# A change to a kernel

A Trainium2 kernel in Tile for eight cores. Each change is traced through the code before it is run; then its result is given, and at the end why.

## The inputs

From the reference program:

~~~python
kernel_name = 'mk_perceiver_d1_seqx_r2_7d2ef6'
~~~

The reference program's inputs, by name, type and shape, before any split over the cores:

~~~text
x: bfloat16 [8, 64, 512]
ctx_768: bfloat16 [8, 1601, 384]
L0_xattn_Wq: bfloat16 [512, 512]
L0_xattn_bq: bfloat16 [512]
L0_xattn_Wk: bfloat16 [512, 384]
L0_xattn_bk: bfloat16 [512]
L0_xattn_Wv: bfloat16 [512, 384]
L0_xattn_bv: bfloat16 [512]
L0_xattn_Wo: bfloat16 [512, 512]
L0_xattn_bo: bfloat16 [512]
L0_attn_Wq: bfloat16 [512, 512]
L0_attn_bq: bfloat16 [512]
L0_attn_Wk: bfloat16 [512, 512]
L0_attn_bk: bfloat16 [512]
L0_attn_Wv: bfloat16 [512, 512]
L0_attn_bv: bfloat16 [512]
L0_attn_Wo: bfloat16 [512, 512]
L0_attn_bo: bfloat16 [512]
L0_ffn_Wg: bfloat16 [8, 512]
L0_ffn_We: bfloat16 [8, 512, 512]
L0_ffn_be: bfloat16 [8, 512]
~~~

## The kernel

This version passes the check below.

~~~python
import concourse.bass as bass
import concourse.tile as tile
from concourse import mybir
from concourse.masks import make_identity
BF = mybir.dt.bfloat16
F32 = mybir.dt.float32
I32 = mybir.dt.int32
A = mybir.AluOpType
AF = mybir.ActivationFunctionType
PE = mybir.EngineType.PE
AX = mybir.AxisListType
NKV, D, T = 1601, 512, 64
SCALE = 1.0 / float(32.0 ** 0.5)
NT = 13
REM = NKV - 128 * (NT - 1)
CH = [0, 256, 768, 1280, 1536, NKV]
CORES = ("core_a", "core_b", "hbm")
def input_shard_spec():
    return {"x": (CORES, None, None), "ctx_768": (CORES, None, None)}
def msz(jt):
    return 128 if jt < NT - 1 else REM
def kernel(tc, ins, outs):
    nc = tc.nc
    out = outs[0]
    x, ctx = ins["x"], ins["ctx_768"]
    mm = nc.tensor.matmul
    def acc(o, l, r, start=False, stop=False, **kw):
        mm(o, l, r, start=start, stop=stop, skip_group_check=True, **kw)
    with (
        tc.sbuf_pool(name="const", bufs=1) as cp,
        tc.sbuf_pool(name="small", bufs=1) as sp,
        tc.sbuf_pool(name="pt", bufs=7) as ptp,
        tc.psum_pool(name="psO", bufs=1) as psO,
        tc.psum_pool(name="psK", bufs=2) as psK,
    ):
        nc.scalar.preload_act_table_set("natural_log_exp_and_others")
        warm = cp.tile([128, 512], BF, name="warm")
        nc.vector.memset(warm[:], 0.0)
        ident = cp.tile([128, 128], BF, name="ident")
        make_identity(nc, ident[:])
        xP = cp.tile([128, 256], BF, name="xP")
        for h in range(2):
            nc.gpsimd.dma_start(out=xP[64 * h:64 * h + 64, :], in_=x[0, :, 256 * h:256 * h + 256])
        rows = cp.tile([1, 512], BF, name="rows")
        bvr = cp.tile([128, 512], BF, name="bvr")
        nc.gpsimd.dma_start(out=rows[0:1, :], in_=ins["L0_xattn_bk"][:].unsqueeze(0))
        bqr = cp.tile([128, 256], BF, name="bqr")
        nc.vector.memset(bqr[:], 0.0)
        wkT = cp.tile([128, 3, 512], BF, name="wkT")
        wvT = cp.tile([128, 3, 512], BF, name="wvT")
        wqT = cp.tile([128, 4, 512], BF, name="wqT")
        ctxT = cp.tile([128, 3, 1616], BF, name="ctxT")
        wkn = cp.tile([128, 4, 384], BF, name="wkn")
        for q in range(2):
            nc.sync.dma_start(out=wkn[:, 2 * q:2 * q + 2, :],
                              in_=ins["L0_xattn_Wk"][256 * q:256 * q + 256, :].rearrange("(m p) c -> p m c", p=128))
        def ctx_load(c):
            hi = CH[c + 1] if c < 3 else 1600
            nc.sync.dma_start_transpose(out=ctxT[:, :, CH[c]:hi], in_=ctx[0, CH[c]:hi, :])
        ctx_load(0)
        ctx_load(1)
        nc.sync.dma_start_transpose(out=wqT[:], in_=ins["L0_xattn_Wq"][:, :])
        nc.sync.dma_start_transpose(out=wvT[:], in_=ins["L0_xattn_Wv"][:, :])
        ctx_load(2)
        ctx_load(3)
        w = {}
        for k in ["L0_xattn_Wo", "L0_attn_Wk", "L0_attn_Wv", "L0_attn_Wq", "L0_attn_Wo"]:
            w[k] = cp.tile([128, 4, 512], BF, name=k)
            nc.sync.dma_start_transpose(out=w[k][:], in_=ins[k][:, :])
        weT = []
        for e in range(8):
            t = cp.tile([128, 4, 512], BF, name=f"weT{e}")
            nc.sync.dma_start_transpose(out=t[:], in_=ins["L0_ffn_We"][e, :, :])
            weT.append(t)
        sel = cp.tile([128, 2, 64], BF, name="sel")
        nc.gpsimd.tensor_tensor(sel[:], ident[:, 0:2].unsqueeze(2).broadcast_to([128, 2, 64]),
                                ident[:, 2:3].unsqueeze(2).broadcast_to([128, 2, 64]), op=A.add)
        ones = cp.tile([128, 128], BF, name="ones")
        nc.vector.memset(ones[:], 1.0)
        eps = cp.tile([128, 1], F32, name="eps")
        nc.vector.memset(eps[:], 1e-5)
        mone = cp.tile([128, 1], F32, name="mone")
        nc.vector.memset(mone[:], -1.0)
        ez = cp.tile([128, 1], F32, name="ez")
        nc.vector.memset(ez[:], 1e-6)
        prow = cp.tile([128, 4, 256], BF, name="prow")
        nc.vector.memset(prow[:], 0.0)
        nc.vector.memset(prow[0:3, 1, :], 1.0)
        rowq = cp.tile([2, 512], BF, name="rowq")
        nc.vector.memset(rowq[:], 1.0)
        be = cp.tile([128, 512], BF, name="be")
        nc.gpsimd.memset(be[:], 0.0)
        cwT = cp.tile([128, 64], BF, name="cwT")
        cws = cp.tile([128, 128], BF, name="cws")
        nc.gpsimd.memset(cws[:], 0.0)
        wg = cp.tile([8, 512], BF, name="wg")
        nc.gpsimd.dma_start(out=bqr[0:2, :], in_=ins["L0_xattn_bq"][:].rearrange("(h c) -> h c", h=2))
        nc.gpsimd.dma_start(out=bvr[:], in_=ins["L0_xattn_bv"][:].partition_broadcast(128))
        with nc.allow_non_contiguous_dma("one row of ctx"):
            for k in range(3):
                nc.gpsimd.dma_start(
                    out=ctxT[:, k, 1600:1601],
                    in_=ctx[0, 1600:1601, 128 * k:128 * k + 128].rearrange("o p -> p o"),
                )
        V = cp.tile([128, NT, 512], BF, name="V")
        for i, k in enumerate(["L0_xattn_bo", "L0_attn_bk", "L0_attn_bv", "L0_attn_bo"]):
            nc.gpsimd.dma_start(out=prow[0:2, i, :], in_=ins[k][:].rearrange("(h c) -> h c", h=2))
        nc.gpsimd.dma_start(out=rowq[0:1, :], in_=ins["L0_attn_bq"][:].unsqueeze(0))
        nc.gpsimd.dma_start(out=be[0:8, :], in_=ins["L0_ffn_be"][:, :])
        nc.gpsimd.dma_start(out=wg[:], in_=ins["L0_ffn_Wg"][:, :])
        nc.gpsimd.memset(cwT[64:128, :], 0.0)
        vo = cp.tile([128, 8, 2, 32], BF, name="vo")
        nc.gpsimd.memset(vo[:, :, 1, :], 1.0)
        KT = cp.tile([128, 4, NKV], BF, name="KT")
        qT = cp.tile([128, 4, 64], BF, name="qT")
        bT = cp.tile([128, 4], F32, name="bT")
        wgT = cp.tile([128, 4, 8], BF, name="wgT")
        fin = cp.tile([128, 256], BF, name="fin")
        flag = cp.tile([1, 1], I32, name="flag")
        def filler(dst, n, cols=128):
            for _ in range(n):
                acc(dst, warm[:, 0:128], warm[:, 0:cols], start=True, stop=True)
        def stats(src):
            st = sp.tile([128, 2, 6], F32, name="st")
            nc.vector.bn_stats(st[:, 0, :], src)
            nc.vector.tensor_copy(st[0:64, 1, :], st[64:128, 0, :])
            nc.vector.tensor_copy(st[64:128, 1, :], st[0:64, 0, :])
            mv = sp.tile([128, 2], F32, name="mv")
            nc.vector.bn_aggr(mv[:], st[:])
            rs = sp.tile([128, 1], F32, name="rs")
            lv = sp.tile([128, 1], F32, name="lv")
            nc.scalar.activation(lv[:], mv[:, 1:2], AF.Ln, bias=eps[:], scale=1.0)
            nc.scalar.activation(rs[:], lv[:], AF.Exp, scale=-0.5)
            return mv, rs, lv
        def turn(tp, xn):
            for c in range(2):
                nc.tensor.transpose(tp[:, c, :, :], xn[:, 128 * c:128 * c + 128], ident[:])
        def ktiles(xT):
            return [xT[:, kt % 2, kt // 2, :] for kt in range(4)]
        def centred(src, mv, name):
            xc = sp.tile([128, src.shape[-1]], BF, name=name)
            nc.vector.tensor_scalar(xc[:], src, mv[:, 0:1], None, op0=A.subtract)
            return xc
        def diagonal(rs):
            dg = sp.tile([128, 128], BF, name="dg")
            nc.vector.tensor_scalar_mul(dg[:], ident[:], rs[:])
            return dg
        def turn_scaled(xc, dg, dst):
            for c in range(2):
                mm(dst[c][:], xc[:, 128 * c:128 * c + 128], dg[:], start=True, stop=True)
            xT = sp.tile([128, 2, 2, 64], BF, name="xT")
            nc.vector.tensor_copy(xT[:, 0].rearrange("p h s -> p (h s)"), dst[0][:])
            nc.scalar.copy(xT[:, 1].rearrange("p h s -> p (h s)"), dst[1][:])
            return xT
        turn_of = [0]
        def proj_tile(shape):
            turn_of[0] += 1
            return psO.tile(shape, F32, name="O1") if turn_of[0] % 3 == 0 else psK.tile(shape, F32, name="kp")
        def kproj(c, ms, act=False, pool=None, mid=None):
            n = CH[c + 1] - CH[c]
            shape = [128, len(ms), 512 // len(ms)]
            ps = pool.tile(shape, F32, name="kp") if pool else proj_tile(shape)
            for q, m in enumerate(ms):
                for k in range(3):
                    mm(ps[:, q, 0:n], wkT[:, k, 128 * m:128 * m + 128], ctxT[:, k, CH[c]:CH[c] + n], start=(k == 0), stop=(k == 2))
            if mid is not None:
                mid()
            dst = KT[:, ms[0]:ms[-1] + 1, CH[c]:CH[c] + n]
            if act:
                nc.scalar.activation(dst[:, 0], ps[:, 0, 0:n], AF.Identity, bias=bT[:, ms[0]:ms[0] + 1], scale=1.0)
            elif len(ms) == 1:
                nc.vector.tensor_scalar_add(dst[:, 0], ps[:, 0, 0:n], bT[:, ms[0]:ms[0] + 1])
            else:
                nc.vector.tensor_tensor(dst, ps[:, :, 0:n], bT[:, ms[0]:ms[-1] + 1].unsqueeze(2).broadcast_to([128, len(ms), n]), op=A.add)
        def vproj(jt):
            n = msz(jt)
            ps = proj_tile([128, 512])
            for k in range(3):
                mm(ps[0:n, :], ctxT[:, k, 128 * jt:128 * jt + n], wvT[:, k, :], start=(k == 0), stop=(k == 2))
            nc.vector.tensor_tensor(V[0:n, jt, :], ps[0:n, :], bvr[0:n, :], op=A.add)
        PT = {}
        PP, PS = {}, {}
        def pair_sum(g):
            PS[g] = cp.tile([128, 4, 256], BF, name=f"ps{g}")
            nc.vector.tensor_tensor(PS[g][:], PP[g][:, 0], PP[g][:, 1], op=A.add)
        def scores(g, pool):
            jts = [jt for jt in (2 * g, 2 * g + 1) if jt < NT]
            s = pool.tile([128, 4, 2, 256], F32, name="s")
            p = ptp.tile([128, 2, 4, 256], BF, name="p")
            for half, jt in enumerate(jts):
                n = msz(jt)
                for m in range(4):
                    for b in range(4):
                        mm(s[0:n, b, half, 64 * m:64 * m + 64], KT[32 * b:32 * b + 32, m, 128 * jt:128 * jt + n],
                           qT[32 * b:32 * b + 32, m, :], start=True, stop=True, tile_position=(32 * b, 0))
                PT[jt] = p[0:n, half]
            for half, jt in enumerate(jts):
                n = msz(jt)
                step = 256 if jt < NT - 1 else 128
                for c in range(0, 256, step):
                    nc.scalar.activation(p[0:n, half, :, c:c + step], s[0:n, :, half, c:c + step], AF.Exp, scale=SCALE)
            PP[g] = p
        def pv(O, jt, b, m, p):
            acc(O[32 * b:32 * b + 32, 64 * m:64 * m + 64], V[0:msz(jt), jt, 128 * m + 32 * b:128 * m + 32 * b + 32], p,
                start=(jt == 0 and m == 0), stop=(jt == NT - 1), tile_position=(0, 32 * b))
        def den(Z, jt, b, m0, m1, p, start):
            acc(Z[32 * b:32 * b + 32, 64 * m0:64 * m1], ones[0:msz(jt), 0:32], p,
                start=start, stop=(jt == NT - 1), tile_position=(0, 32 * b))
        def residual():
            R = psK.tile([128, 256], F32, name="kp")
            acc(R[:], ident[:], xP[:], start=True)
            acc(R[:], sel[:], prow[:, 0, :])
            return R
        def recip_den(Z):
            ld = sp.tile([128, 256], F32, name="ld")
            rd = [sp.tile([128, 128], F32, name=f"rd{c}") for c in range(2)]
            nc.scalar.activation(ld[:], Z[:], AF.Ln)
            for c in range(2):
                nc.scalar.activation(rd[c][:], ld[:, 128 * c:128 * c + 128], AF.Exp, scale=-1.0)
            return ld, rd
        def normalise(O, rd):
            ob = sp.tile([128, 256], BF, name="ob")
            for c in range(2):
                sl = slice(128 * c, 128 * c + 128)
                nc.vector.tensor_tensor(ob[:, sl], O[:, sl], rd[c][:], op=A.mult)
            return ob
        def tail(R, ob, ld, sc, psY, check):
            woT = w["L0_xattn_Wo"]
            for m in range(4):
                for h in range(2):
                    acc(R[64 * h:64 * h + 64, :], ob[:, 64 * m:64 * m + 64], woT[:, m, 256 * h:256 * h + 256], stop=(m == 3))
            Kp = psO.tile([128, 256], F32, name="O0")
            Vp = psO.tile([128, 256], F32, name="O1")
            Qp = [psY.tile([128, 2, 64], F32, name="y2"), psK.tile([128, 2, 64], F32, name="kp")]
            acc(Kp[:], sel[:], prow[:, 1, :], start=True)
            acc(Vp[:], sel[:], prow[:, 2, :], start=True)
            for g in range(4):
                acc(Qp[g // 2][:, g % 2, :], rowq[0:2, 128 * g:128 * g + 128], ones[0:2, 0:64], start=(g % 2 == 0))
            filler(sc[:, 0:128], 14)
            mv, rs, lv = stats(R[:])
            xc = centred(R[:], mv, "xc")
            xT = ktiles(turn_scaled(xc, diagonal(rs), [psY.tile([128, 128], F32, name=f"y{c}") for c in range(2)]))
            acc(R[:], sel[:], prow[:, 3, :])
            wq2, wk2, wv2, wo2 = (w["L0_attn_" + k] for k in ("Wq", "Wk", "Wv", "Wo"))
            for k in (0, 2, 1, 3):
                for h in range(2):
                    acc(Kp[64 * h:64 * h + 64, :], xT[k], wk2[:, k, 256 * h:256 * h + 256], stop=(k == 3))
            for k in range(4):
                for h in range(2):
                    acc(Vp[64 * h:64 * h + 64, :], xT[k], wv2[:, k, 256 * h:256 * h + 256], stop=(k == 3))
            for g in range(4):
                for k in range(4):
                    acc(Qp[g // 2][:, g % 2, :], wq2[:, k, 128 * g:128 * g + 128], xT[k], stop=(k == 3))
            ek = sp.tile([128, 256], F32, name="ek")
            eq = sp.tile([128, 256], F32, name="eq")
            okm = sp.tile([128, 1], F32, name="okm")
            okb = sp.tile([128, 1], BF, name="okb")
            if check:
                nc.vector.tensor_reduce(okm[:], ld[:], axis=AX.X, op=A.max, apply_absolute_value=True)
                nc.vector.tensor_scalar(okb[:], okm[:], 46.0, None, op0=A.is_le)
            phk = sp.tile([128, 256], BF, name="phk")
            phq = sp.tile([128, 256], BF, name="phq")
            nc.scalar.activation(ek[:], Kp[:], AF.Exp, bias=mone[:], scale=1.0)
            nc.scalar.copy(vo[:, :, 0, :], Vp[:].rearrange("p (g e) -> p g e", e=32))
            nc.vector.scalar_tensor_tensor(phk[:], ek[:], 1.0, Kp[:], op0=A.min, op1=A.max)
            for c in range(2):
                sl = slice(128 * c, 128 * c + 128)
                nc.scalar.activation(eq[:, sl], Qp[c][:].rearrange("p g s -> p (g s)"), AF.Exp, bias=mone[:], scale=1.0)
            kv = [psY.tile([128, 2, 64], F32, name=f"y{h}") for h in range(2)]
            for g in range(2):
                for b in range(4):
                    for h in range(2):
                        mm(kv[h][32 * b:32 * b + 32, g, :], phk[64 * h:64 * h + 64, 128 * g + 32 * b:128 * g + 32 * b + 32],
                           vo[64 * h:64 * h + 64, 4 * g + b, :, :], start=True, stop=True, tile_position=(64 * h, 32 * b))
            kvs = [sp.tile([128, 2, 64], BF, name=f"kvs{h}") for h in range(2)]
            for c in range(2):
                nc.scalar.copy(kvs[c][:], kv[c][:])
            for c in range(2):
                sl = slice(128 * c, 128 * c + 128)
                nc.vector.scalar_tensor_tensor(phq[:, sl], eq[:, sl], 1.0, Qp[c][:].rearrange("p g s -> p (g s)"), op0=A.min, op1=A.max)
            filler(sc[:, 0:128], 8)
            dnp = [psO.tile([128, 2, 64], F32, name="O0"), psY.tile([128, 2, 64], F32, name="y0")]
            nmp = psO.tile([128, 256], F32, name="O1")
            for n in (1, 0):
                for g in range(4):
                    dst = dnp[g // 2][:, g % 2, :] if n else nmp[:, 64 * g:64 * g + 64]
                    for b in range(4):
                        sl = slice(32 * b, 32 * b + 32)
                        mm(dst[sl], kvs[g // 2][sl, g % 2, 32 * n:32 * n + 32],
                           phq[sl, 64 * g:64 * g + 64], start=True, stop=True, tile_position=(32 * b, 32 * b))
            if check:
                okp = psY.tile([1, 1], F32, name="y1")
                mm(okp[:], ones[:, 0:1], okb[:], start=True, stop=True)
            dn = sp.tile([128, 256], F32, name="dn")
            o2 = sp.tile([128, 256], BF, name="o2")
            half = [slice(128 * c, 128 * c + 128) for c in range(2)]
            for c in range(2):
                nc.scalar.activation(dn[:, half[c]], dnp[c][:].rearrange("p g s -> p (g s)"), AF.Ln, bias=ez[:], scale=1.0)
            for c in range(2):
                nc.scalar.activation(dn[:, half[c]], dn[:, half[c]], AF.Exp, scale=-1.0)
                nc.vector.tensor_tensor(o2[:, half[c]], nmp[:, half[c]], dn[:, half[c]], op=A.mult)
            if check:
                nc.vector.tensor_copy(flag[:], okp[:])
            filler(sc[:, 0:128], 12)
            for k in range(4):
                for h in range(2):
                    acc(R[64 * h:64 * h + 64, :], o2[:, 64 * k:64 * k + 64], wo2[:, k, 256 * h:256 * h + 256], stop=(k == 3))
            Y = {}
            for es, tag in (((0, 1), "y0"), ((2, 3), "y1")):
                yt = psY.tile([128, 2, 256], F32, name=tag)
                for q, e in enumerate(es):
                    Y[e] = yt[:, q, :]
            sc2 = psO.tile([128, 512], F32, name="O0")
            good = nc.values_load(flag[0:1, 0:1], min_val=0, max_val=128) if check else None
            filler(sc2[:, 0:128], 13)
            mv, rs, lv = stats(R[:])
            xh = [centred(R[:, half[c]], mv, f"xh{c}") for c in range(2)]
            xl = sp.tile([128, 256], BF, name="xl")
            for c in range(2):
                nc.vector.scalar_tensor_tensor(xl[:, half[c]], R[:, half[c]], mv[:, 0:1], xh[c][:], op0=A.subtract, op1=A.subtract)
            hp = [psY.tile([128, 2, 64], BF, name=f"y{2 + c}") for c in range(2)]
            hT = sp.tile([128, 2, 2, 64], BF, name="hT")
            lp = psO.tile([128, 2, 2, 64], BF, name="O1")
            lT = sp.tile([128, 2, 2, 64], BF, name="lT")
            for c in range(2):
                nc.tensor.transpose(hp[c][:], xh[c][:], ident[:])
                nc.scalar.copy(hT[:, c], hp[c][:])
            sd = sp.tile([128, 1], F32, name="sd")
            nc.scalar.activation(sd[:], lv[:], AF.Exp, scale=0.5)
            x2 = sp.tile([128, 256], F32, name="x2")
            nc.scalar.copy(x2[:], R[:])
            xT = ktiles(hT)
            G = psO.tile([128, 8], F32, name="O0")
            def gate(part):
                l = ktiles((hT, lT)[part])
                for k in range(4):
                    for h in range(2):
                        acc(G[64 * h:64 * h + 64, :], l[k], wgT[:, k, :], start=(part == 0 and k == 0), stop=(part == 1 and k == 3))
            def expert(e, dst, l, start, ks=(0, 2, 1, 3)):
                for k in ks:
                    for h in range(2):
                        acc(dst[64 * h:64 * h + 64, :], l[k], weT[e][:, k, 256 * h:256 * h + 256], start=(start and k == 0), stop=(k == 3))
            expert(0, Y[0], xT, True, (0, 2))
            turn(lp, xl)
            nc.vector.tensor_copy(lT[:], lp[:])
            expert(0, Y[0], xT, True, (1, 3))
            gate(0)
            gate(1)
            mx = sp.tile([128, 8], F32, name="mx")
            nc.vector.max(mx[:], G[:])
            gap = sp.tile([128, 1], F32, name="gap")
            nc.vector.tensor_tensor(gap[:], mx[:, 1:2], mx[:, 0:1], op=A.subtract)
            ge = [sp.tile([128, 8], F32, name=f"ge{q}") for q in range(2)]
            for q in range(2):
                nc.vector.tensor_scalar(ge[q][:], G[:], mx[:, q:q + 1], None, op0=A.is_ge)
            w2 = sp.tile([128, 1], F32, name="w2")
            nc.scalar.activation(w2[:], gap[:], AF.Exp, scale=rs[:])
            cw = sp.tile([128, 8], F32, name="cw")
            cwu = sp.tile([128, 8], BF, name="cwu")
            cwf = sp.tile([128, 8], F32, name="cwf")
            d2 = sp.tile([128, 1], F32, name="d2")
            nc.vector.scalar_tensor_tensor(cwu[:], ge[0][:], w2[:], ge[1][:], op0=A.max, op1=A.mult)
            nc.vector.scalar_tensor_tensor(cwf[:], ge[0][:], w2[:], ge[1][:], op0=A.max, op1=A.mult)
            nc.vector.tensor_scalar(d2[:], w2[:], 1.0, sd[:], op0=A.add, op1=A.mult)
            nc.vector.reciprocal(d2[:], d2[:])
            nc.scalar.activation(cw[:], cwf[:], AF.Copy, scale=d2[:])
            for e in range(1, 3):
                expert(e, Y[e], xT, True)
            bcw = [psY.tile([128, 64], F32, name="y2"), psY.tile([128, 3, 64], F32, name="y3")]
            for q in range(4):
                mm(bcw[q > 0][:, q - 1, :] if q else bcw[0][:], cwu[:, 4 + q:5 + q].broadcast_to([128, 128]), ident[:, 0:64], start=True, stop=True)
            bcs = sp.tile([128, 3, 64], BF, name="bcs")
            xs = {}
            def weigh(e, row):
                xs[e] = sp.tile([128, 4, 64], BF, name=f"xs{e}")
                nc.vector.tensor_tensor(xs[e][:], hT[:].rearrange("p c h s -> p (c h) s"),
                                        row.unsqueeze(1).broadcast_to([128, 4, 64]), op=A.mult)
            tm = {}
            for e in (1, 3):
                tm[e] = sp.tile([128, 256], F32, name=f"tm{e}")
            expert(3, Y[3], xT, True)
            S = [psK.tile([128, 128], F32, name="kp") for c in range(2)]
            weigh(4, bcw[0][:])
            nc.scalar.copy(bcs[:], bcw[1][:])
            nc.scalar.activation(cws[:, 0:8], cwu[:], AF.Copy, scale=sd[:])
            ct = psO.tile([64, 64], F32, name="O1")
            ya = sp.tile([128, 256], F32, name="ya")
            nc.vector.scalar_tensor_tensor(ya[:], Y[0], cw[:, 0:1], x2[:], op0=A.mult, op1=A.add)
            for e in (3, 1):
                nc.scalar.activation(tm[e][:], Y[e], AF.Copy, scale=cw[:, e:e + 1])
            weigh(5, bcs[:, 0, :])
            weigh(6, bcs[:, 1, :])
            weigh(7, bcs[:, 2, :])
            nc.vector.scalar_tensor_tensor(ya[:], Y[2], cw[:, 2:3], ya[:], op0=A.mult, op1=A.add)
            nc.gpsimd.tensor_tensor(tm[1][:], tm[1][:], tm[3][:], op=A.add)
            def weighed(e, c, ks=range(4)):
                for k in ks:
                    for h in range(2):
                        acc(S[c][64 * h:64 * h + 64, :], xs[e][:, 2 * (k % 2) + k // 2, :],
                            weT[e][:, k, 256 * h + 128 * c:256 * h + 128 * c + 128], start=(e == 4 and k == 0), stop=(e == 7 and k == 3))
            for e in range(4, 7):
                for k in range(4):
                    for c in range(2):
                        weighed(e, c, [k])
                if e == 4:
                    mm(ct[:], cws[:, 0:64], ident[:, 0:64], start=True, stop=True)
                    nc.scalar.copy(cwT[0:64, :], ct[:])
                if e == 6:
                    for c in range(2):
                        for h in range(2):
                            acc(S[c][64 * h:64 * h + 64, :], cwT[:], be[:, 256 * h + 128 * c:256 * h + 128 * c + 128])
            for c in range(2):
                weighed(7, c)
            for c in range(2):
                sl = slice(128 * c, 128 * c + 128)
                nc.vector.tensor_tensor(ya[:, sl], ya[:, sl], tm[1][:, sl], op=A.add)
            for c in range(2):
                sl = slice(128 * c, 128 * c + 128)
                nc.vector.scalar_tensor_tensor(fin[:, sl], S[c][:], d2[:], ya[:, sl], op0=A.mult, op1=A.add)
            return good
        def exact(O, Z, psY):
            for t in range(2):
                for b in range(4):
                    mx4 = sp.tile([128, 4], F32, name="mx4")
                    nmx = sp.tile([128, 1], F32, name="nmx")
                    pn = sp.tile([128, 1616], BF, name="pn")
                    pt2 = sp.tile([128, NT, 128], BF, name="pt2")
                    ch = []
                    for c in range(4):
                        n = min(512, NKV - 512 * c)
                        st = psY.tile([128, 512], F32, name=f"y{c}")
                        for a in range(2):
                            mm(st[64 * a:64 * a + 64, 0:n], qT[32 * b:32 * b + 32, 2 * t + a, :],
                               KT[32 * b:32 * b + 32, 2 * t + a, 512 * c:512 * c + n], start=True, stop=True, tile_position=(32 * b, 64 * a))
                        nc.vector.tensor_reduce(mx4[:, c:c + 1], st[:, 0:n], axis=AX.X, op=A.max)
                        ch.append((st, n))
                    nc.vector.tensor_reduce(nmx[:], mx4[:], axis=AX.X, op=A.max)
                    nc.vector.tensor_scalar_mul(nmx[:], nmx[:], -SCALE)
                    for c, (st, n) in enumerate(ch):
                        nc.scalar.activation(pn[:, 512 * c:512 * c + n], st[:, 0:n], AF.Exp, bias=nmx[:], scale=SCALE)
                    for g in range(0, NT, 4):
                        ptp2 = psK.tile([128, 4, 128], BF, name="kp")
                        for jt in range(g, min(g + 4, NT)):
                            nc.tensor.transpose(ptp2[0:msz(jt), jt - g, :], pn[:, 128 * jt:128 * jt + msz(jt)], ident[:])
                        for jt in range(g, min(g + 4, NT)):
                            nc.vector.tensor_copy(pt2[0:msz(jt), jt, :], ptp2[0:msz(jt), jt - g, :])
                    for jt in range(NT):
                        p = pt2[0:msz(jt), jt, :]
                        den(Z, jt, b, 2 * t, 2 * t + 2, p, jt == 0 and t == 0)
                        for a in range(2):
                            m = 2 * t + a
                            pv(O, jt, b, m, p[:, 64 * a:64 * a + 64])
        with tc.manual_schedule(engines={PE, mybir.EngineType.DVE, mybir.EngineType.Activation}):
            with tc.psum_pool(name="psA", bufs=4) as psA:
                scr = psO.tile([128, 512], F32, name="O0")
                filler(scr[:], 5, 512)
                def key_bias():
                    bps = psO.tile([128, 4], F32, name="O1")
                    for m in range(4):
                        mm(bps[:, m:m + 1], rows[0:1, 128 * m:128 * m + 128], ones[0:1, 0:1], start=True, stop=True)
                    nc.vector.tensor_copy(bT[:], bps[:])
                for m in range(4):
                    wp = psA.tile([128, 3, 128], BF, name="kp")
                    for k in range(3):
                        nc.tensor.transpose(wp[:, k, :], wkn[:, m, 128 * k:128 * k + 128], ident[:])
                    (nc.vector.tensor_copy, nc.scalar.copy)[m % 2](wkT[:, :, 128 * m:128 * m + 128], wp[:])
                kproj(0, [0], False, psA, key_bias)
                kproj(0, [1], True, psA)
                mv, rs, lv = stats(xP[:])
                kproj(0, [2], False, psA)
                kproj(0, [3], True, psA)
                xn = sp.tile([128, 256], BF, name="xn")
                nc.vector.tensor_scalar(xn[:], xP[:], mv[:, 0:1], rs[:], op0=A.subtract, op1=A.mult)
                kproj(1, [0], False, psA)
                kproj(1, [1], True, psA)
                xT = sp.tile([128, 2, 2, 64], BF, name="xT")
                def turn_query():
                    tp = psO.tile([128, 2, 2, 64], BF, name="O1")
                    turn(tp, xn)
                    nc.vector.tensor_copy(xT[:], tp[:])
                kproj(1, [2], False, psA, turn_query)
                xT = ktiles(xT)
                kproj(1, [3], True, psA)
            with tc.psum_pool(name="psS", bufs=1) as psS:
                qp = psO.tile([128, 256], F32, name="O0")
                acc(qp[:], sel[:], bqr[:], start=True)
                for kt in range(4):
                    for h in range(2):
                        acc(qp[64 * h:64 * h + 64, :], xT[kt], wqT[:, kt, 256 * h:256 * h + 256], stop=(kt == 3))
                qs = sp.tile([128, 256], BF, name="qs")
                nc.scalar.copy(qs[:], qp[:])
                vproj(0)
                qtp = psO.tile([128, 2, 2, 64], BF, name="O0")
                for c in range(2):
                    nc.tensor.transpose(qtp[:, c, :, :], qs[:, 128 * c:128 * c + 128], ident[:])
                nc.scalar.copy(qT[:].rearrange("p (h c) s -> p c h s", h=2), qtp[:])
                vproj(1)
                bw = psO.tile([128, 4, 8], F32, name="O0")
                for k in range(4):
                    mm(bw[:, k, :], wg[:, 128 * k:128 * k + 128], ident[0:8, 0:8], start=True, stop=True)
                nc.vector.tensor_copy(wgT[:], bw[:])
                scores(0, psS)
                O = psO.tile([128, 256], F32, name="O0")
                def run(*steps):
                    for st in steps:
                        if st[0] == "k":
                            kproj(st[1], st[2:])
                        elif st[0] == "ka":
                            kproj(st[1], st[2:], True)
                        elif st[0] == "v":
                            vproj(st[1])
                        elif st[0] == "s":
                            scores(st[1], psS)
                        elif st[0] == "+":
                            pair_sum(st[1])
                        elif st[0] == "o":
                            for jt in st[1:]:
                                for m in range(4):
                                    for b in range(4):
                                        pv(O, jt, b, m, PT[jt][:, b, 64 * m:64 * m + 64])
                run(("v", 2), ("k", 2, 0), ("k", 2, 1), ("s", 1), ("k", 2, 2), ("ka", 2, 3), ("v", 3), ("+", 0),
                    ("s", 2), ("v", 4), ("+", 1), ("v", 5), ("o", 0, 1, 2, 3), ("s", 3), ("k", 3, 0, 1), ("k", 3, 2, 3),
                    ("k", 4, 0, 1, 2, 3), ("+", 2), ("s", 4), ("v", 6), ("v", 7), ("v", 8), ("+", 3), ("s", 5), ("v", 9), ("+", 4),
                    ("o", 4, 5, 6, 7), ("v", 10), ("s", 6), ("+", 5), ("v", 11), ("v", 12))
                Z = psO.tile([128, 256], F32, name="O1")
                for g in range(6):
                    for b in range(4):
                        den(Z, 0, b, 0, 4, PS[g][:, b, :], g == 0)
                for b in range(4):
                    den(Z, NT - 1, b, 0, 4, PT[NT - 1][:, b, :], False)
                ld, rd = recip_den(Z)
                run(("o", 8, 9, 10, 11, 12))
                R = residual()
                ob = normalise(O, rd)
            with tc.psum_pool(name="psY", bufs=1) as psY:
                sc = psY.tile([128, 512], F32, name="y3")
                good = tail(R, ob, ld, sc, psY, True)
                with tc.If(good < 128):
                    O = psO.tile([128, 256], F32, name="O0")
                    Z = psO.tile([128, 256], F32, name="O1")
                    exact(O, Z, psY)
                    R = residual()
                    ld, rd = recip_den(Z)
                    ob = normalise(O, rd)
                    sc = psY.tile([128, 512], F32, name="y3")
                    tail(R, ob, ld, sc, psY, False)
        cuts = [0, 32, 64, 96, 128]
        part = [slice(a, b) for a, b in zip(cuts, cuts[1:])]
        nq = len(part)
        every = [cp.tile([128, 8, 256], BF, name=f"every{q}") for q in range(nq)]
        with tc.collective(replica_groups=[list(range(8))], shared_outs=[every[q][part[q]] for q in range(nq)], sems=nq) as cc:
            inc = [cc.remote_dma_broadcast_einops(every[q][part[q]], fin[part[q]], remote_sem=cc.sems[q],
                                                  repeat="R p f -> S p R f") for q in range(nq)]
            for q in range(nq):
                cc.wait_inc(cc.sems[q], inc[q], acquire=[every[q][part[q]]])
        for q in range(nq):
            h, r, n = cuts[q] // 64, cuts[q] % 64, cuts[q + 1] - cuts[q]
            eng = nc.scalar if q % 2 else nc.sync
            eng.dma_start(out=out[:, r:r + n, 256 * h:256 * h + 256].rearrange("b s c -> s b c"), in_=every[q][part[q]])
~~~

## The check

Each version is built for the chip and then run in the instruction-level simulator with its race detector on. The run must end, and the outputs must be finite and agree with the reference within bounds. A version can fail by a data race, a semaphore race, a deadlock, NaN or inf, wrong values, a read of memory that it has not written, or a refusal by the build. The simulator fills memory that was never written with NaN and refuses most reads of bytes that still belong to an earlier tile. Tile gives a tile its slot at its first write; tiles of one tag take their slots in the order in which the code first writes them, while other ready work may be reordered; a deadlock over slots is found when the kernel is built.

## Change 1, to the kernel above

~~~diff
--- before.py
+++ after.py
@@ -67,6 +67,8 @@
         for k in ["L0_xattn_Wo", "L0_attn_Wk", "L0_attn_Wv", "L0_attn_Wq", "L0_attn_Wo"]:
             w[k] = cp.tile([128, 4, 512], BF, name=k)
             nc.sync.dma_start_transpose(out=w[k][:], in_=ins[k][:, :])
+        won = cp.tile([128, 4, 512], BF, name="won")
+        nc.sync.dma_start(out=won[:], in_=ins["L0_attn_Wo"][:, :].rearrange("(m p) c -> p m c", p=128))
         weT = []
         for e in range(8):
             t = cp.tile([128, 4, 512], BF, name=f"weT{e}")
@@ -224,7 +226,8 @@
                 sl = slice(128 * c, 128 * c + 128)
                 nc.vector.tensor_tensor(ob[:, sl], O[:, sl], rd[c][:], op=A.mult)
             return ob
-        def tail(R, ob, ld, sc, psY, check):
+        def tail(R, ob, ld, psY, check):
+            half = [slice(128 * c, 128 * c + 128) for c in range(2)]
             woT = w["L0_xattn_Wo"]
             for m in range(4):
                 for h in range(2):
@@ -236,11 +239,26 @@
             acc(Vp[:], sel[:], prow[:, 2, :], start=True)
             for g in range(4):
                 acc(Qp[g // 2][:, g % 2, :], rowq[0:2, 128 * g:128 * g + 128], ones[0:2, 0:64], start=(g % 2 == 0))
-            filler(sc[:, 0:128], 14)
+            wgp = psY.tile([128, 5, 8], F32, name="y3")
+            for m in range(4):
+                for k in range(4):
+                    mm(wgp[:, m, :], won[:, k, 128 * m:128 * m + 128], wgT[:, k, :], start=(k == 0), stop=(k == 3))
+            for k in range(4):
+                mm(wgp[:, 4, :], ones[:], wgT[:, k, :], start=(k == 0), stop=(k == 3))
+            yt = [psY.tile([128, 128], F32, name=f"y{c}") for c in range(2)]
+            filler(yt[0][:], 8)
             mv, rs, lv = stats(R[:])
             xc = centred(R[:], mv, "xc")
-            xT = ktiles(turn_scaled(xc, diagonal(rs), [psY.tile([128, 128], F32, name=f"y{c}") for c in range(2)]))
+            wgo = [sp.tile([128, 4, 8], BF, name=f"wgo{q}") for q in range(2)]
+            nwg = sp.tile([128, 8], F32, name="nwg")
+            nc.scalar.copy(wgo[0][:], wgp[:, 0:4, :])
+            nc.scalar.activation(nwg[:], wgp[:, 4, :], AF.Copy, scale=-1.0)
+            xT = ktiles(turn_scaled(xc, diagonal(rs), yt))
             acc(R[:], sel[:], prow[:, 3, :])
+            rh = sp.tile([128, 256], BF, name="rh")
+            rl = sp.tile([128, 256], BF, name="rl")
+            nc.scalar.copy(rh[:], R[:])
+            nc.vector.tensor_tensor(wgo[1][:], wgp[:, 0:4, :], wgo[0][:], op=A.subtract)
             wq2, wk2, wv2, wo2 = (w["L0_attn_" + k] for k in ("Wq", "Wk", "Wv", "Wo"))
             for k in (0, 2, 1, 3):
                 for h in range(2):
@@ -258,6 +276,7 @@
             if check:
                 nc.vector.tensor_reduce(okm[:], ld[:], axis=AX.X, op=A.max, apply_absolute_value=True)
                 nc.vector.tensor_scalar(okb[:], okm[:], 46.0, None, op0=A.is_le)
+            nc.vector.tensor_tensor(rl[:], R[:], rh[:], op=A.subtract)
             phk = sp.tile([128, 256], BF, name="phk")
             phq = sp.tile([128, 256], BF, name="phq")
             nc.scalar.activation(ek[:], Kp[:], AF.Exp, bias=mone[:], scale=1.0)
@@ -278,7 +297,11 @@
             for c in range(2):
                 sl = slice(128 * c, 128 * c + 128)
                 nc.vector.scalar_tensor_tensor(phq[:, sl], eq[:, sl], 1.0, Qp[c][:].rearrange("p g s -> p (g s)"), op0=A.min, op1=A.max)
-            filler(sc[:, 0:128], 8)
+            rp = psY.tile([128, 2, 2, 2, 64], BF, name="y3")
+            for q, r in enumerate((rh, rl)):
+                turn(rp[:, q], r)
+            rT = sp.tile([128, 2, 2, 2, 64], BF, name="rT")
+            nc.vector.tensor_copy(rT[:], rp[:])
             dnp = [psO.tile([128, 2, 64], F32, name="O0"), psY.tile([128, 2, 64], F32, name="y0")]
             nmp = psO.tile([128, 256], F32, name="O1")
             for n in (1, 0):
@@ -293,7 +316,6 @@
                 mm(okp[:], ones[:, 0:1], okb[:], start=True, stop=True)
             dn = sp.tile([128, 256], F32, name="dn")
             o2 = sp.tile([128, 256], BF, name="o2")
-            half = [slice(128 * c, 128 * c + 128) for c in range(2)]
             for c in range(2):
                 nc.scalar.activation(dn[:, half[c]], dnp[c][:].rearrange("p g s -> p (g s)"), AF.Ln, bias=ez[:], scale=1.0)
             for c in range(2):
@@ -301,60 +323,48 @@
                 nc.vector.tensor_tensor(o2[:, half[c]], nmp[:, half[c]], dn[:, half[c]], op=A.mult)
             if check:
                 nc.vector.tensor_copy(flag[:], okp[:])
-            filler(sc[:, 0:128], 12)
+            G = psY.tile([128, 8], F32, name="y2")
+            sc = psY.tile([128, 512], F32, name="y3")
+            def gate(l, wt, first=False, last=False):
+                for k in range(4):
+                    for h in range(2):
+                        acc(G[64 * h:64 * h + 64, :], l[k], wt[:, k, :], start=(first and k == 0), stop=(last and k == 3))
+            for q in range(2):
+                gate(ktiles(rT[:, q]), wgT, first=(q == 0))
+            filler(sc[:, 0:128], 9)
             for k in range(4):
                 for h in range(2):
                     acc(R[64 * h:64 * h + 64, :], o2[:, 64 * k:64 * k + 64], wo2[:, k, 256 * h:256 * h + 256], stop=(k == 3))
-            Y = {}
-            for es, tag in (((0, 1), "y0"), ((2, 3), "y1")):
-                yt = psY.tile([128, 2, 256], F32, name=tag)
-                for q, e in enumerate(es):
-                    Y[e] = yt[:, q, :]
-            sc2 = psO.tile([128, 512], F32, name="O0")
+            for q in range(2):
+                gate([o2[:, 64 * k:64 * k + 64] for k in range(4)], wgo[q], last=(q == 1))
+            y01 = psY.tile([128, 2, 256], F32, name="y0")
+            y2 = psY.tile([128, 256], F32, name="y1")
+            Y = [y01[:, 0, :], y01[:, 1, :], y2[:]]
             good = nc.values_load(flag[0:1, 0:1], min_val=0, max_val=128) if check else None
-            filler(sc2[:, 0:128], 13)
+            filler(sc[:, 0:128], 11)
             mv, rs, lv = stats(R[:])
             xh = [centred(R[:, half[c]], mv, f"xh{c}") for c in range(2)]
-            xl = sp.tile([128, 256], BF, name="xl")
-            for c in range(2):
-                nc.vector.scalar_tensor_tensor(xl[:, half[c]], R[:, half[c]], mv[:, 0:1], xh[c][:], op0=A.subtract, op1=A.subtract)
-            hp = [psY.tile([128, 2, 64], BF, name=f"y{2 + c}") for c in range(2)]
+            hp = [psO.tile([128, 2, 64], BF, name=f"O{c}") for c in range(2)]
             hT = sp.tile([128, 2, 2, 64], BF, name="hT")
-            lp = psO.tile([128, 2, 2, 64], BF, name="O1")
-            lT = sp.tile([128, 2, 2, 64], BF, name="lT")
             for c in range(2):
                 nc.tensor.transpose(hp[c][:], xh[c][:], ident[:])
                 nc.scalar.copy(hT[:, c], hp[c][:])
+            xT = ktiles(hT)
             sd = sp.tile([128, 1], F32, name="sd")
             nc.scalar.activation(sd[:], lv[:], AF.Exp, scale=0.5)
-            x2 = sp.tile([128, 256], F32, name="x2")
-            nc.scalar.copy(x2[:], R[:])
-            xT = ktiles(hT)
-            G = psO.tile([128, 8], F32, name="O0")
-            def gate(part):
-                l = ktiles((hT, lT)[part])
-                for k in range(4):
-                    for h in range(2):
-                        acc(G[64 * h:64 * h + 64, :], l[k], wgT[:, k, :], start=(part == 0 and k == 0), stop=(part == 1 and k == 3))
-            def expert(e, dst, l, start, ks=(0, 2, 1, 3)):
-                for k in ks:
-                    for h in range(2):
-                        acc(dst[64 * h:64 * h + 64, :], l[k], weT[e][:, k, 256 * h:256 * h + 256], start=(start and k == 0), stop=(k == 3))
-            expert(0, Y[0], xT, True, (0, 2))
-            turn(lp, xl)
-            nc.vector.tensor_copy(lT[:], lp[:])
-            expert(0, Y[0], xT, True, (1, 3))
-            gate(0)
-            gate(1)
+            lg = sp.tile([128, 8], F32, name="lg")
+            nc.vector.scalar_tensor_tensor(lg[:], nwg[:], mv[:, 0:1], G[:], op0=A.mult, op1=A.add)
             mx = sp.tile([128, 8], F32, name="mx")
-            nc.vector.max(mx[:], G[:])
+            nc.vector.max(mx[:], lg[:])
             gap = sp.tile([128, 1], F32, name="gap")
             nc.vector.tensor_tensor(gap[:], mx[:, 1:2], mx[:, 0:1], op=A.subtract)
             ge = [sp.tile([128, 8], F32, name=f"ge{q}") for q in range(2)]
             for q in range(2):
-                nc.vector.tensor_scalar(ge[q][:], G[:], mx[:, q:q + 1], None, op0=A.is_ge)
+                nc.vector.tensor_scalar(ge[q][:], lg[:], mx[:, q:q + 1], None, op0=A.is_ge)
             w2 = sp.tile([128, 1], F32, name="w2")
             nc.scalar.activation(w2[:], gap[:], AF.Exp, scale=rs[:])
+            x2 = sp.tile([128, 256], F32, name="x2")
+            nc.scalar.copy(x2[:], R[:])
             cw = sp.tile([128, 8], F32, name="cw")
             cwu = sp.tile([128, 8], BF, name="cwu")
             cwf = sp.tile([128, 8], F32, name="cwf")
@@ -363,46 +373,41 @@
             nc.vector.scalar_tensor_tensor(cwf[:], ge[0][:], w2[:], ge[1][:], op0=A.max, op1=A.mult)
             nc.vector.tensor_scalar(d2[:], w2[:], 1.0, sd[:], op0=A.add, op1=A.mult)
             nc.vector.reciprocal(d2[:], d2[:])
+            def expert(e):
+                for k in (0, 2, 1, 3):
+                    for h in range(2):
+                        acc(Y[e][64 * h:64 * h + 64, :], xT[k], weT[e][:, k, 256 * h:256 * h + 256], start=(k == 0), stop=(k == 3))
+            expert(0)
+            expert(1)
+            bcw = psY.tile([128, 5, 64], F32, name="y3")
+            for q in range(5):
+                for j in range(2):
+                    mm(bcw[64 * j:64 * j + 64, q, :], cwu[:, 3 + q:4 + q].broadcast_to([128, 64]), ident[:, 0:64], start=True, stop=True)
+            bcs = sp.tile([128, 5, 64], BF, name="bcs")
+            nc.scalar.copy(bcs[:], bcw[:])
             nc.scalar.activation(cw[:], cwf[:], AF.Copy, scale=d2[:])
-            for e in range(1, 3):
-                expert(e, Y[e], xT, True)
-            bcw = [psY.tile([128, 64], F32, name="y2"), psY.tile([128, 3, 64], F32, name="y3")]
-            for q in range(4):
-                mm(bcw[q > 0][:, q - 1, :] if q else bcw[0][:], cwu[:, 4 + q:5 + q].broadcast_to([128, 128]), ident[:, 0:64], start=True, stop=True)
-            bcs = sp.tile([128, 3, 64], BF, name="bcs")
+            nc.scalar.activation(cws[:, 0:8], cwu[:], AF.Copy, scale=sd[:])
+            ct = psO.tile([64, 64], F32, name="O0")
             xs = {}
-            def weigh(e, row):
+            for e in range(3, 8):
                 xs[e] = sp.tile([128, 4, 64], BF, name=f"xs{e}")
                 nc.vector.tensor_tensor(xs[e][:], hT[:].rearrange("p c h s -> p (c h) s"),
-                                        row.unsqueeze(1).broadcast_to([128, 4, 64]), op=A.mult)
-            tm = {}
-            for e in (1, 3):
-                tm[e] = sp.tile([128, 256], F32, name=f"tm{e}")
-            expert(3, Y[3], xT, True)
+                                        bcs[:, e - 3, :].unsqueeze(1).broadcast_to([128, 4, 64]), op=A.mult)
+            ya = sp.tile([128, 256], F32, name="ya")
+            for e in range(3):
+                nc.vector.scalar_tensor_tensor(ya[:], Y[e], cw[:, e:e + 1], ya[:] if e else x2[:], op0=A.mult, op1=A.add)
+            expert(2)
             S = [psK.tile([128, 128], F32, name="kp") for c in range(2)]
-            weigh(4, bcw[0][:])
-            nc.scalar.copy(bcs[:], bcw[1][:])
-            nc.scalar.activation(cws[:, 0:8], cwu[:], AF.Copy, scale=sd[:])
-            ct = psO.tile([64, 64], F32, name="O1")
-            ya = sp.tile([128, 256], F32, name="ya")
-            nc.vector.scalar_tensor_tensor(ya[:], Y[0], cw[:, 0:1], x2[:], op0=A.mult, op1=A.add)
-            for e in (3, 1):
-                nc.scalar.activation(tm[e][:], Y[e], AF.Copy, scale=cw[:, e:e + 1])
-            weigh(5, bcs[:, 0, :])
-            weigh(6, bcs[:, 1, :])
-            weigh(7, bcs[:, 2, :])
-            nc.vector.scalar_tensor_tensor(ya[:], Y[2], cw[:, 2:3], ya[:], op0=A.mult, op1=A.add)
-            nc.gpsimd.tensor_tensor(tm[1][:], tm[1][:], tm[3][:], op=A.add)
             def weighed(e, c, ks=range(4)):
                 for k in ks:
                     for h in range(2):
                         acc(S[c][64 * h:64 * h + 64, :], xs[e][:, 2 * (k % 2) + k // 2, :],
-                            weT[e][:, k, 256 * h + 128 * c:256 * h + 128 * c + 128], start=(e == 4 and k == 0), stop=(e == 7 and k == 3))
-            for e in range(4, 7):
+                            weT[e][:, k, 256 * h + 128 * c:256 * h + 128 * c + 128], start=(e == 3 and k == 0), stop=(e == 7 and k == 3))
+            for e in range(3, 7):
                 for k in range(4):
                     for c in range(2):
                         weighed(e, c, [k])
-                if e == 4:
+                if e == 3:
                     mm(ct[:], cws[:, 0:64], ident[:, 0:64], start=True, stop=True)
                     nc.scalar.copy(cwT[0:64, :], ct[:])
                 if e == 6:
@@ -412,11 +417,7 @@
             for c in range(2):
                 weighed(7, c)
             for c in range(2):
-                sl = slice(128 * c, 128 * c + 128)
-                nc.vector.tensor_tensor(ya[:, sl], ya[:, sl], tm[1][:, sl], op=A.add)
-            for c in range(2):
-                sl = slice(128 * c, 128 * c + 128)
-                nc.vector.scalar_tensor_tensor(fin[:, sl], S[c][:], d2[:], ya[:, sl], op0=A.mult, op1=A.add)
+                nc.vector.scalar_tensor_tensor(fin[:, half[c]], S[c][:], d2[:], ya[:, half[c]], op0=A.mult, op1=A.add)
             return good
         def exact(O, Z, psY):
             for t in range(2):
@@ -533,8 +534,7 @@
                 R = residual()
                 ob = normalise(O, rd)
             with tc.psum_pool(name="psY", bufs=1) as psY:
-                sc = psY.tile([128, 512], F32, name="y3")
-                good = tail(R, ob, ld, sc, psY, True)
+                good = tail(R, ob, ld, psY, True)
                 with tc.If(good < 128):
                     O = psO.tile([128, 256], F32, name="O0")
                     Z = psO.tile([128, 256], F32, name="O1")
@@ -542,8 +542,7 @@
                     R = residual()
                     ld, rd = recip_den(Z)
                     ob = normalise(O, rd)
-                    sc = psY.tile([128, 512], F32, name="y3")
-                    tail(R, ob, ld, sc, psY, False)
+                    tail(R, ob, ld, psY, False)
         cuts = [0, 32, 64, 96, 128]
         part = [slice(a, b) for a, b in zip(cuts, cuts[1:])]
         nq = len(part)
~~~

### Trace

1. Hunks in order.
 - `won`: new 4 KiB/partition const tile, loaded on sync from `L0_attn_Wo`.
 - `tail` loses `sc` and takes `half` at its head.
 - The first filler becomes `wgp` (tag `y3`) plus fillers into `yt[0]` (`y0`).
 - `wgo`, `nwg`, `rh`, `rl` are new small tiles.
 - The second filler becomes `rp` (`y3`) and `rT`.
 - `G` moves to `y2`, the later `sc` to `y3`, and the gate is accumulated from `rT` and `o2`.
 - `Y` becomes `y01` (`y0`) and `y2` (tag `y1`), for three experts only.
 - `hp` moves to `O0`/`O1`. `xl`, `lp`, `lT` go. `lg` replaces `G` in the top-2.
 - `expert` is redefined. `bcw` is one five-row tile (`y3`), `ct` moves to `O0`, and experts 3 to 7 are weighed.
 - The `ya` loop and `expert(2)` are re-ordered. `tm` goes.
 - Both call sites drop `sc`.

2. Space. Is there room for `won`? The const pool sums to about 144 KB, `pt` is 7 x 4096 = 28 KB, and `small` is near 25 KB, against about 208 KiB usable (the Trainium skill's SBUF page). Four more KiB leaves well over 5 KiB.

3. Does `wgp` hold the right product? `won[p, k, c]` = Wo[128k+p, c]. `mm(wgp[:, m, :], won[:, k, 128 * m:128 * m + 128], wgT[:, k, :], ...)` sums over output features 128k+p and leaves input feature 128m+j against 8 experts. At m=0, k=0 starts and k=3 ends; m=2 and m=3 do likewise. Each group closes before the next starts in that bank, so the bit clear of a later `start` strikes only finished sums (the PSUM page: a clear drops bits, not data). `wgp[:, 4, :]` is the sum of each row of Wg on every partition. `wgT` was written in the `psS` block by `nc.vector.tensor_copy(wgT[:], bw[:])`. This closes.

4. Are the PSUM operands legal? `wgo[1]` reads `wgp` and the SBUF tile `wgo[0]`; `rl` reads `R` and the SBUF tile `rh`; `lg` reads `nwg`, a scalar and `G`. Each has one PSUM tensor input, as the PSUM page requires of VectorE.

5. Does tag `y3` chain cleanly? `wgp` is read by `wgo[0]`, `nwg` (ACT) and `wgo[1]` (DVE). `rp` is first written after the kv matmuls. DVE has `wgo[1]` ahead of `rl` and `phk`, so `rp`'s wait can be met. `rT`'s copy frees `rp` for `sc`, and `sc` has only PE writes before `bcw`. There is no cycle.

6. Tags `y0`, `y1`, `y2`. `yt[0]` takes fillers and then `turn_scaled`, both on PE. `kv` follows the xT copies. `dnp[1]` follows `kvs[0]`, and `okp` follows `kvs[1]`. `G` at `y2` follows `Qp[0]`, last read by `phq[:, 0:128]`, which is earlier on DVE. This is consistent.

7. Is the gate arithmetic right? `rh` is copied after `acc(R[:], sel[:], prow[:, 3, :])`, so the output bias is in it. `turn(rp[:, q], r)` gives feature 256h+128c+p, and `ktiles` picks c = kt%2, h = kt//2, which is feature 128kt. `G` starts at q=0, k=0 for each half, and every later matmul adds: q=1, then `o2` with `wgo[0]` and `wgo[1]`. `lg = nwg * mean + G` is the sum of wg·(R − mean). This equals the old centred logits, still scaled by `rs` in `w2`. The values agree.

8. `bcw`: for q=0, `cwu[:, 3:4]` broadcast to 64 columns against `ident[:, 0:64]` leaves cwu[t, 3]; q=2 gives expert 5 and q=4 gives expert 7. `bcs[:, e - 3, :]` matches at e=3, 5 and 7. `S` starts at `e == 3 and k == 0`. The indices are right.

9. Who writes `Y[2]` before its first read? `Y = [y01[:, 0, :], y01[:, 1, :], y2[:]]`, where `y2` is a fresh tile of tag `y1`. Its only writer is the `acc(Y[e]...)` inside `expert`, called with e=2. The printed order after the reciprocal is `expert(0)`, `expert(1)`, `bcw`, `bcs`, `cw`, `cws`, the `xs` loop, then `for e in range(3): nc.vector.scalar_tensor_tensor(ya[:], Y[e], cw[:, e:e + 1], ya[:] if e else x2[:], ...)`, and only then `expert(2)`.
 - Trip e=0 reads `y01[:, 0, :]`, written by `expert(0)`.
 - Trip e=1 reads `y01[:, 1, :]`, written by `expert(1)`.
 - Trip e=2 reads `y2`, which no earlier line writes.

10. Could scheduling put `expert(2)` first? Dependencies are tracked from access history in trace order. A read traced before the write makes the later write wait on the read (WAR), not the read on the write. The block is also under `tc.manual_schedule` for PE, DVE and Activation. So no order gives the read its data.

11. Could the bytes be harmlessly valid? The bank of `y1` last held `okp`, before it `kv[1]`, and those belong to earlier tiles. Tile gives `y2` its slot only at its first write, in `expert(2)`. At the read, `y2` has either no slot or another tile's bytes, and the simulator refuses the latter. Accidental zeros are not available, and even stale data would omit expert 2.

12. Remaining places. `hp` on `O0`/`O1` follows `dnp[0]` (read by Ln) and `nmp` (read by the `o2` products). `ct` on `O0` follows the copy of `hp[0]`. `S` takes the two `kp` slots after `x2` has copied `R` and `phq` has read `Qp[1]`; `rh`, `rl` and `stats` are earlier. `expert(0)` starts both halves of `y01[:, 0, :]`, and `expert(1)` clears the same bank's bits only after expert 0 is complete. Nothing further turns up.

13. Weighing. One fault is found, and it holds on every schedule: the third `ya` trip reads `y2` ahead of its only writer. It should surface as a read of a tile never written. Because the slot comes with the first write, the builder could instead report this as a refusal, or as a wait between the read and `expert(2)`; the printed lines do not show its wording. The forecast is a failure by reading unwritten memory.

Verdict before the run: it reads memory that it has not written, or goes out of bounds (chance of passing: 3 in 100).

### Result

The version read memory that it had not written, or went out of bounds.

~~~text
concourse.bass_interp.WorkerFailure: Worker process crashed during simulation: 1 (exit code 1), 2 (exit code 1), 3 (exit code 1), 4 (exit code 1), 5 (exit code 1), 6 (exit code 1), 7 (exit code 1), 8 (exit code 1)
Worker 1 raised RuntimeError: Attempt to read data for psum tensor y1_1199 (id: 66) accessed memory that's potentially conflicting with
- s_677 (line 190, id: 41)
- s_789 (line 190, id: 44)
- y1_1071 (line 288, 
~~~

## Trying a fix

Step 9 found this: `y1_1199` is the `y2` tile of tag `y1`, read by the third `ya` trip before `expert(2)`. The message calls the accessed memory potentially conflicting with `s_677`, `s_789` and `y1_1071` (line 288), where it is cut. The matmuls must precede the loop.

~~~diff
--- before.py
+++ after.py
@@ -395,7 +395,7 @@
                                         bcs[:, e - 3, :].unsqueeze(1).broadcast_to([128, 4, 64]), op=A.mult)
             ya = sp.tile([128, 256], F32, name="ya")
+            expert(2)
             for e in range(3):
                 nc.vector.scalar_tensor_tensor(ya[:], Y[e], cw[:, e:e + 1], ya[:] if e else x2[:], op0=A.mult, op1=A.add)
-            expert(2)
             S = [psK.tile([128, 128], F32, name="kp") for c in range(2)]
             def weighed(e, c, ks=range(4)):
~~~

`expert(2)` now gives `y2` its slot and data before the third trip reads it. For its slot it waits only for the earlier `y1` tile, whose `flag` or `kvs[1]` copy comes earlier, so no cycle arises. PE keeps the same instruction order and no space is added. The remaining risk is a fault the crash hid, such as in the rebuilt gate sums or the precision of expert 3's weighed path; both look sound, so a pass is likely. Chance of passing: 88 in 100.

The patched version passed the check.

The pass confirms that the third `ya` trip now reads a `y2` that is already written; the patched version was not run on a chip. This cures the fault: the read now waits for `expert(2)`, with no order beyond that need. It gives up no part of the change, and PE's instruction order is unchanged. The pass does not prove the rebuilt gate or the weighed expert 3 separately, and nothing printed shows whether the `tc.If` arm ran.

## Why change 1 failed

The rule that decides the case comes from the check: most reads of bytes that still belong to an earlier tile are refused, this VectorE read among them. A read traced before its write makes that write wait for the read and gives the read no data. Before the change, `for e in range(1, 3)` called `expert` ahead of the `ya` line that reads `Y[2]`.

By the code a chip would be harmed too (not run): `ya` would take leftover PSUM contents times `cw[:, 2:3]` in place of expert 2's product.

The trace in hindsight. The forecast was right. Step 9 decided it by running the three trips of the `ya` loop; step 10 rightly closed the way out through scheduling. The result settles the doubt left in steps 11 and 13: the build accepted the version and the simulator refused the read as touching bytes of earlier tiles, so it was neither a build refusal nor a wait that never ends. Step 11 names `okp` and `kv[1]` as the earlier holders. Counted from the diff's hunk headers, the line that the message gives for its listed `y1` tile is the `kv = [...]` line, so that tile is a `kv[1]`; whether `okp` is listed too is cut off. The patched version keeps the accesses closed in steps 3 to 8, and its pass is consistent with them.

To carry over. When a change moves or re-groups the producers of tiles held in a list, run the consuming loop trip by trip and find, for each entry, the call that writes it earlier in code order; under Tile a later write only waits for the read and cannot supply it.
